# Extra matmuls into an idle PSUM bank in the TensorE schedule of the last gram rounds

A Trainium2 kernel in raw Bass, reviewed for correctness before it was run.

## The reference

~~~python
import numpy as np
import jax
import jax.numpy as jnp
def _softmax(x, axis=-1):
    return jax.nn.softmax(x, axis=axis)
def _gelu(x):
    return jax.nn.gelu(x, approximate=True)
def _silu(x):
    return jax.nn.silu(x)
def _sigmoid(x):
    return jax.nn.sigmoid(x)
def _layernorm(x, axis=-1, eps=1e-05):
    m = jnp.mean(x, axis=axis, keepdims=True)
    v = jnp.var(x, axis=axis, keepdims=True)
    return (x - m) / jnp.sqrt(v + eps)
def _scatter_add(tgt, idx, src, axis=0):
    return tgt.at[idx].add(src)
def _segment_sum(src, seg, n):
    return jax.ops.segment_sum(src, seg, n)
kernel_name = 'mk_dlrm_tower_d1_rec_r8_547c8e'
def setup_inputs(seed: int=0):
    np.random.seed(seed)
    _w = jnp.asarray
    def _rec_inputs():
        import jax
        import jax.numpy as jnp
        _tk = jax.random.key(seed)
        ids = jnp.stack([jax.random.randint(jax.random.fold_in(_tk, 200 + f), (512,), 0, v, jnp.int32) for f, v in enumerate([125000, 1000, 1000, 12500, 1000, 12500, 12500, 12500, 1250, 12500, 12500, 12500, 1250, 1250, 12500, 1250, 1000, 1000, 1000, 1250, 1000, 1000, 1250, 1250, 1000, 1000])], axis=1)
        tbl_0 = 0.05 * jax.random.normal(jax.random.fold_in(_tk, 500 + 0), (125000, 128), jnp.float32)
        tbl_1 = 0.05 * jax.random.normal(jax.random.fold_in(_tk, 500 + 1), (1000, 128), jnp.float32)
        tbl_2 = 0.05 * jax.random.normal(jax.random.fold_in(_tk, 500 + 2), (1000, 128), jnp.float32)
        tbl_3 = 0.05 * jax.random.normal(jax.random.fold_in(_tk, 500 + 3), (12500, 128), jnp.float32)
        tbl_4 = 0.05 * jax.random.normal(jax.random.fold_in(_tk, 500 + 4), (1000, 128), jnp.float32)
        tbl_5 = 0.05 * jax.random.normal(jax.random.fold_in(_tk, 500 + 5), (12500, 128), jnp.float32)
        tbl_6 = 0.05 * jax.random.normal(jax.random.fold_in(_tk, 500 + 6), (12500, 128), jnp.float32)
        tbl_7 = 0.05 * jax.random.normal(jax.random.fold_in(_tk, 500 + 7), (12500, 128), jnp.float32)
        tbl_8 = 0.05 * jax.random.normal(jax.random.fold_in(_tk, 500 + 8), (1250, 128), jnp.float32)
        tbl_9 = 0.05 * jax.random.normal(jax.random.fold_in(_tk, 500 + 9), (12500, 128), jnp.float32)
        tbl_10 = 0.05 * jax.random.normal(jax.random.fold_in(_tk, 500 + 10), (12500, 128), jnp.float32)
        tbl_11 = 0.05 * jax.random.normal(jax.random.fold_in(_tk, 500 + 11), (12500, 128), jnp.float32)
        tbl_12 = 0.05 * jax.random.normal(jax.random.fold_in(_tk, 500 + 12), (1250, 128), jnp.float32)
        tbl_13 = 0.05 * jax.random.normal(jax.random.fold_in(_tk, 500 + 13), (1250, 128), jnp.float32)
        tbl_14 = 0.05 * jax.random.normal(jax.random.fold_in(_tk, 500 + 14), (12500, 128), jnp.float32)
        tbl_15 = 0.05 * jax.random.normal(jax.random.fold_in(_tk, 500 + 15), (1250, 128), jnp.float32)
        tbl_16 = 0.05 * jax.random.normal(jax.random.fold_in(_tk, 500 + 16), (1000, 128), jnp.float32)
        tbl_17 = 0.05 * jax.random.normal(jax.random.fold_in(_tk, 500 + 17), (1000, 128), jnp.float32)
        tbl_18 = 0.05 * jax.random.normal(jax.random.fold_in(_tk, 500 + 18), (1000, 128), jnp.float32)
        tbl_19 = 0.05 * jax.random.normal(jax.random.fold_in(_tk, 500 + 19), (1250, 128), jnp.float32)
        tbl_20 = 0.05 * jax.random.normal(jax.random.fold_in(_tk, 500 + 20), (1000, 128), jnp.float32)
        tbl_21 = 0.05 * jax.random.normal(jax.random.fold_in(_tk, 500 + 21), (1000, 128), jnp.float32)
        tbl_22 = 0.05 * jax.random.normal(jax.random.fold_in(_tk, 500 + 22), (1250, 128), jnp.float32)
        tbl_23 = 0.05 * jax.random.normal(jax.random.fold_in(_tk, 500 + 23), (1250, 128), jnp.float32)
        tbl_24 = 0.05 * jax.random.normal(jax.random.fold_in(_tk, 500 + 24), (1000, 128), jnp.float32)
        tbl_25 = 0.05 * jax.random.normal(jax.random.fold_in(_tk, 500 + 25), (1000, 128), jnp.float32)
        _rk = jax.random.fold_in(_tk, 7)
        r_bottom_output = -0.000520686 + 1.00062 * jax.random.normal(jax.random.fold_in(_rk, 101), (512, 128), jnp.float32)
        W_top1 = 0.0456912 * jax.random.normal(jax.random.fold_in(_tk, 801), (479, 512), jnp.float32)
        W_top2 = 0.0441942 * jax.random.normal(jax.random.fold_in(_tk, 802), (512, 256), jnp.float32)
        W_top3 = 0.0625 * jax.random.normal(jax.random.fold_in(_tk, 803), (256, 1), jnp.float32)
        b_top1 = jnp.zeros((512,), jnp.float32)
        b_top2 = jnp.zeros((256,), jnp.float32)
        return (r_bottom_output, ids, tbl_0, tbl_1, tbl_2, tbl_3, tbl_4, tbl_5, tbl_6, tbl_7, tbl_8, tbl_9, tbl_10, tbl_11, tbl_12, tbl_13, tbl_14, tbl_15, tbl_16, tbl_17, tbl_18, tbl_19, tbl_20, tbl_21, tbl_22, tbl_23, tbl_24, tbl_25, W_top1, b_top1, W_top2, b_top2, W_top3)
    r_bottom_output, ids, tbl_0, tbl_1, tbl_2, tbl_3, tbl_4, tbl_5, tbl_6, tbl_7, tbl_8, tbl_9, tbl_10, tbl_11, tbl_12, tbl_13, tbl_14, tbl_15, tbl_16, tbl_17, tbl_18, tbl_19, tbl_20, tbl_21, tbl_22, tbl_23, tbl_24, tbl_25, W_top1, b_top1, W_top2, b_top2, W_top3 = _rec_inputs()
    def _L0_rec_setup():
        import jax, jax.numpy as jnp
        import numpy as np
        NUM_FEATURES = 27
        _TRIU_I, _TRIU_J = np.triu_indices(NUM_FEATURES, k=1)
        key = jax.random.key(seed)
        k1, k2 = jax.random.split(key)
        bottom_output = jax.random.normal(k1, (2048, 128), dtype=jnp.float32)
        embeddings = jax.random.normal(k2, (2048, 26, 128), dtype=jnp.float32)
        return {'bottom_output': bottom_output, 'embeddings': embeddings}
    _L0_rec_all = _L0_rec_setup()
    _L0_rec_in = {k: v for k, v in _L0_rec_all.items() if k in ()}
    del _L0_rec_all
    return {'r_bottom_output': r_bottom_output, 'ids': ids, 'tbl_0': tbl_0, 'tbl_1': tbl_1, 'tbl_2': tbl_2, 'tbl_3': tbl_3, 'tbl_4': tbl_4, 'tbl_5': tbl_5, 'tbl_6': tbl_6, 'tbl_7': tbl_7, 'tbl_8': tbl_8, 'tbl_9': tbl_9, 'tbl_10': tbl_10, 'tbl_11': tbl_11, 'tbl_12': tbl_12, 'tbl_13': tbl_13, 'tbl_14': tbl_14, 'tbl_15': tbl_15, 'tbl_16': tbl_16, 'tbl_17': tbl_17, 'tbl_18': tbl_18, 'tbl_19': tbl_19, 'tbl_20': tbl_20, 'tbl_21': tbl_21, 'tbl_22': tbl_22, 'tbl_23': tbl_23, 'tbl_24': tbl_24, 'tbl_25': tbl_25, 'W_top1': W_top1, 'b_top1': b_top1, 'W_top2': W_top2, 'b_top2': b_top2, 'W_top3': W_top3}
def reference(r_bottom_output, ids, tbl_0, tbl_1, tbl_2, tbl_3, tbl_4, tbl_5, tbl_6, tbl_7, tbl_8, tbl_9, tbl_10, tbl_11, tbl_12, tbl_13, tbl_14, tbl_15, tbl_16, tbl_17, tbl_18, tbl_19, tbl_20, tbl_21, tbl_22, tbl_23, tbl_24, tbl_25, W_top1, b_top1, W_top2, b_top2, W_top3):
    import jax
    import jax.numpy as jnp
    def _L0_rec_ref(bottom_output, embeddings):
        import jax, jax.numpy as jnp
        import numpy as np
        NUM_FEATURES = 27
        _TRIU_I, _TRIU_J = np.triu_indices(NUM_FEATURES, k=1)
        all_emb = jnp.concatenate([bottom_output[:, None, :], embeddings], axis=1)
        gram = jnp.einsum('bfd,bgd->bfg', all_emb, all_emb)
        return gram[:, _TRIU_I, _TRIU_J]
    e = jnp.stack([tbl_0[ids[:, 0]], tbl_1[ids[:, 1]], tbl_2[ids[:, 2]], tbl_3[ids[:, 3]], tbl_4[ids[:, 4]], tbl_5[ids[:, 5]], tbl_6[ids[:, 6]], tbl_7[ids[:, 7]], tbl_8[ids[:, 8]], tbl_9[ids[:, 9]], tbl_10[ids[:, 10]], tbl_11[ids[:, 11]], tbl_12[ids[:, 12]], tbl_13[ids[:, 13]], tbl_14[ids[:, 14]], tbl_15[ids[:, 15]], tbl_16[ids[:, 16]], tbl_17[ids[:, 17]], tbl_18[ids[:, 18]], tbl_19[ids[:, 19]], tbl_20[ids[:, 20]], tbl_21[ids[:, 21]], tbl_22[ids[:, 22]], tbl_23[ids[:, 23]], tbl_24[ids[:, 24]], tbl_25[ids[:, 25]]], axis=1)
    z = _L0_rec_ref(r_bottom_output, e)
    z = z.reshape(z.shape[0], -1)
    h = jnp.concatenate([z, r_bottom_output], axis=1)
    h = jnp.maximum(h @ W_top1 + b_top1, 0.0)
    h = jnp.maximum(h @ W_top2 + b_top2, 0.0)
    y = h @ W_top3
    return y
_drawn_inputs = setup_inputs
def setup_inputs(seed=0):
    import zlib
    import numpy as np
    out = dict(_drawn_inputs(seed))
    spreads = {'b_top1': (0.0, 0.1), 'b_top2': (0.0, 0.1)}
    factors = {}
    for name, (base, spread) in spreads.items():
        noise = np.random.default_rng([zlib.crc32(name.encode()), seed]).standard_normal(out[name].shape)
        drawn = base * np.exp(spread * noise) if base else spread * noise
        out[name] = jnp.asarray(drawn.astype(out[name].dtype))
    for name, factor in factors.items():
        out[name] = (out[name] * factor).astype(out[name].dtype)
    return out
~~~

## The kernel before

This version passed the check below.

~~~python
from contextlib import ExitStack
import concourse.bass as bass
from concourse import mybir
F32 = mybir.dt.float32
F32R = mybir.dt.float32r
I32 = mybir.dt.int32
I16 = mybir.dt.int16
ALU = mybir.AluOpType
ACT = mybir.ActivationFunctionType
B = 512
D = 128
TABLES = 26
NF = TABLES + 1
LANES = 128
TILES = B // LANES
Q = 4
QP = 32
FP = 28
U = LANES // Q
LOOKED_UP = [1, 2, 4, 8, 16, 17, 18, 20, 21, 24, 25]
LONG = [8]
NL = len(LOOKED_UP)
GATHERED = [i for i in range(TABLES) if i not in LOOKED_UP]
NG = len(GATHERED)
SLOTS = [i + 1 for i in GATHERED + LOOKED_UP] + [0]
GROUP = 4
GROUPS = [range(a, min(a + GROUP, NG)) for a in range(0, NG, GROUP)]
TURNS = len(GROUPS)
KP = 128
RUNS = (7, 9)
REST = (1000 - KP * RUNS[0], 1250 - KP * RUNS[1])
KCS = tuple(n + 1 for n in RUNS)
MAX_KC = max(KCS)
MAX_HALF = MAX_KC // 2
DELTAS = NF // 2
WRAP = NF - 1
ZG = 9
ZC = NF // ZG
ZK = ZG * DELTAS
H1, H2 = 512, 256
M1 = H1 // 128
UNIT = 16
UNITS = U // UNIT
STEPS = 8
STEP = U // STEPS
BANKS = 2
GPS = 2
TOP_FROM = 3
TOP = 3
LOOK = 4
WARM_UP = 3
WARM_ON = 2
OH_RING = 4
HL_RING = 2
RAW_RING = 4
FIRST = 4
FAR_RING = 3
def slot_of(j):
    return NG + j
def chunks(j):
    return KCS[1] if LOOKED_UP[j] in LONG else KCS[0]
def base_column(j):
    return 1 if LOOKED_UP[j] in LONG else 0
def looks(first, end, behind):
    order = []
    for j in range(first, end):
        if j + 1 < NL:
            order.append(("compare", j + 1, 0))
        order.append(("look", j, 0))
        if j in behind:
            order.append(("turn", *behind[j]))
    return order
def pairs(t):
    return [("pairs", t, c) for c in range(ZC)]
def l1(t, first=0):
    return [("l1", t, part) for part in range(first, 2 * ZC)]
def gram(t, first=0, end=STEPS):
    return [("gram", t, part) for part in range(first, end)]
BEHIND = {1: (0, 0), 2: (0, 1), 3: (0, 2), 4: (0, 3), 6: (1, 0), 7: (1, 1), 8: (1, 2), 9: (1, 3)}
AHEAD = [("compare", 0, 0)] + looks(0, NL - 7, BEHIND)
def last_l1():
    order = [("pairs", 3, 0), ("l2", 3, 0), ("l1", 3, 0), ("pairs", 3, 1), ("l1", 3, 1), ("pairs", 3, 2)]
    return order + l1(3, 2) + [("l2", 3, 1)]
def layer1(t, among, behind):
    return [("pairs", t, 0), ("pairs", t, 1), *among, ("l1", t, 0), ("l1", t, 1), ("pairs", t, 2), *behind, *l1(t, 2)]
GRAMS = [(looks(NL - 7, NL - 6, BEHIND), [("bottom", 0, 0), *gram(0, 0, 3)]),
         (looks(NL - 6, NL - 5, BEHIND), gram(0, 3, 6)),
         (looks(NL - 5, NL - 4, BEHIND), [*gram(0, 6, 8), *gram(1, 0, 1)]),
         (looks(NL - 4, NL - 3, BEHIND), [("bottom", 0, 1), *gram(1, 1, 4)]),
         (looks(NL - 3, NL - 2, BEHIND), [*gram(1, 4, 7), ("turn", 2, 0)]),
         (looks(NL - 2, NL - 1, BEHIND), [*gram(1, 7, 8), *layer1(0, [("bottom", 1, 0)], [("turn", 2, 1), ("turn", 2, 2)]), ("bottom", 1, 1)]),
         (looks(NL - 1, NL, BEHIND), [*layer1(1, [("bottom", 2, 0)], [("turn", 2, 3)]), *gram(2, 0, 2)])]
BETWEEN = [("l2", 0, 1), *gram(2, 2, 4), ("bottom", 2, 1), *gram(2, 4, 6), ("l2", 1, 1), *gram(2, 6, 8)]
LAST_GRAM = [([("turn", 3, 0), ("turn", 3, 1)], [("turn", 3, 3), *gram(3, 0, 3)]),
              (layer1(2, [("bottom", 3, 0)], [])[0:5], gram(3, 3, 6)),
              ([*layer1(2, [], [])[4:], ("turn", 3, 2)], gram(3, 6, 8))]
AFTER = [("l2", 2, 1), ("bottom", 3, 1), *last_l1()]
def in_rounds(segments):
    return [s for first, _ in segments for s in first] + [s for _, second in segments for s in second]
ORDER = AHEAD + in_rounds(GRAMS) + BETWEEN + in_rounds(LAST_GRAM) + AFTER
USES = [s for s in ORDER if s[0] in ("turn", "pairs")]
def bank(step, i, part=0):
    return USES.index((step, i, part)) % BANKS
def gram_bank(t, unit):
    return (UNITS * t + unit) % GPS
def top_bank(n):
    return TOP_FROM + (n + 1) % TOP
def look_bank(j):
    return j % LOOK
def spread_bank(j):
    return LOOK + j if j < 2 else look_bank(j)
def paired(j):
    return j % 2 == 1
def chunk_rows(j, c):
    return REST[base_column(j)] if c == chunks(j) - 1 else KP
def by_act(j):
    return LOOKED_UP[j] in LONG or paired(j) and j < NL - 1
def act_made(j):
    return sum(by_act(i) for i in range(j + 1))
def turn_count(t, g):
    return TURNS * t + g + 1
def tower(nc, bottom, ids, ids_t, ids_16, tables, w1, b1, w2, b2, w3, out):
    ctx = ExitStack()
    with ctx:
        def sb(name, shape, dt=F32):
            return ctx.enter_context(nc.sbuf_tensor(name, shape, dt))
        def sem(name):
            return ctx.enter_context(nc.semaphore(name))
        with (nc.sbuf_tensor("ids_b", [128, NL - FIRST, B], I16) as ids_b, nc.sbuf_tensor("far", [KP, FAR_RING, B], F32) as far,
              nc.sbuf_tensor("away", [KP, B], F32) as away, nc.sbuf_tensor("idt_h", [NL, B], I16) as idt_h,
              nc.sbuf_tensor("idt_i", [NL, B], I32) as idt_i, nc.sbuf_tensor("idt", [128, B], F32R) as idt,
              nc.sbuf_tensor("pick", [128, FIRST], F32R) as pick):
            pass
        gram = sb("gram", [128, 2, NF, U])
        pairs = sb("pairs", [128, NF - 1 + DELTAS, QP])
        zt = sb("zt", [ZK, 2, ZC, LANES])
        h1 = sb("h1", [128, 2, M1, LANES])
        z = sb("z", [128, NF * DELTAS])
        h2 = sb("h2", [128, H2])
        h2w = sb("h2w", [128, H2])
        y_col = sb("y_col", [LANES, TILES, QP])
        y_row = sb("y_row", [LANES, TILES, QP])
        ids_sb = sb("ids_sb", [128, TILES * TABLES], I32)
        bot = sb("bot", [128, B])
        rows = sb("rows", [128, TILES, NG, D])
        emb = sb("emb", [128, TILES, LANES, FP])
        raw = sb("raw", [KP, RAW_RING, MAX_KC * D])
        hi = sb("hi", [KP, HL_RING, MAX_KC * D], F32R)
        lo = sb("lo", [KP, HL_RING, MAX_KC * D], F32R)
        onehot = sb("onehot", [KP, OH_RING, MAX_HALF, B], F32R)
        row_i = sb("row_i", [KP, 2 * len(RUNS)], I32)
        scrap = sb("scrap", [KP, 1])
        row_f = sb("row_f", [KP, 2 * len(RUNS)])
        ident = sb("ident", [128, 128])
        w1z = sb("w1z", [ZK, ZC, H1])
        w1b = sb("w1b", [128, H1])
        w2_sb = sb("w2_sb", [128, M1, H2])
        w3_b = sb("w3_b", [128, H2])
        b1_sb = sb("b1_sb", [128, M1])
        b2_b = sb("b2_b", [128, H2])
        ring = ctx.enter_context(nc.psum_tensor("ring", [128, BANKS, 512], F32))
        acc = ctx.enter_context(nc.psum_tensor("acc", [128, TOP_FROM + TOP, 512], F32))
        ids_in = sem("ids_in")
        bot_in = sem("bot_in")
        w_in = sem("w_in")
        w1b_in = sem("w1b_in")
        first_raw_in = sem("first_raw_in")
        raw_in = [sem(f"raw_in{k}") for k in range(RAW_RING)]
        rows_in = [[sem(f"rows_in{t}_{g}") for g in range(TURNS)] for t in range(TILES)]
        out_done = sem("out_done")
        ident_set = sem("ident_set")
        ones_set = sem("ones_set")
        row_set = sem("row_set")
        row_ready = sem("row_ready")
        raw_clear = sem("raw_clear")
        hi_ready = sem("hi_ready")
        lo_ready = sem("lo_ready")
        idb_in = [sem(f"idb_in{k}") for k in range((NL - FIRST + 1) // 2)]
        idt_in = sem("idt_in")
        idt_zero = sem("idt_zero")
        idt_ready = sem("idt_ready")
        idt_stored = sem("idt_stored")
        pick_ready = sem("pick_ready")
        first_ready = sem("first_ready")
        ids_spread = sem("ids_spread")
        far_ready = sem("far_ready")
        away_ready = sem("away_ready")
        oh_dve = sem("oh_dve")
        oh_act = sem("oh_act")
        oh_used = sem("oh_used")
        emb_last = sem("emb_last")
        turned = sem("turned")
        emb_look = sem("emb_look")
        emb_bot = sem("emb_bot")
        emb_turned = sem("emb_turned")
        gram_done = sem("gram_done")
        cut_act = sem("cut_act")
        cut_dve = sem("cut_dve")
        pairs_ready = sem("pairs_ready")
        z_ready = sem("z_ready")
        pairs_done = sem("pairs_done")
        zt_ready = sem("zt_ready")
        l1_done = sem("l1_done")
        h1_ready = sem("h1_ready")
        l2_done = sem("l2_done")
        h2_ready = sem("h2_ready")
        y_zero = sem("y_zero")
        y_summed = sem("y_summed")
        y_ready = sem("y_ready")
        def l2_out(t):
            b = GPS if t < TILES - 1 else top_bank(2 * t - 1)
            return acc[:, b, 0:H2]
        block = ctx.enter_context(nc.Block())
        @block.sync
        def _(sp):
            def load_runs(j, c0, c1, landed):
                n = chunks(j) - 1
                table = tables[LOOKED_UP[j]][0:KP * n, :].rearrange("(p k) d -> p (k d)", k=n)
                sp.dma_start(raw[:, j % RAW_RING, c0 * D:c1 * D], table[:, c0 * D:c1 * D]).then_inc(landed, 16)
            def load_rest(j, landed):
                n = chunks(j) - 1
                sp.dma_start(raw[0:chunk_rows(j, n), j % RAW_RING, n * D:(n + 1) * D],
                             tables[LOOKED_UP[j]][KP * n:, :]).then_inc(landed, 16)
            def load_rows(j):
                load_runs(j, 0, chunks(j) - 1, raw_in[j % RAW_RING])
                load_rest(j, raw_in[j % RAW_RING])
            def load_ids(k):
                first, end = 2 * k, min(2 * k + 2, NL - FIRST)
                sp.dma_start(ids_b[:, first:end, :].rearrange("p j b -> p (j b)"),
                             ids_16[FIRST + first:FIRST + end, :].rearrange("j b -> (j b)").unsqueeze(0)
                             .broadcast_to([128, (end - first) * B])).then_inc(idb_in[k], 16)
            sp.dma_start(idt_i[:], ids_t).then_inc(idt_in, 16)
            load_runs(0, 0, chunks(0) // 2, first_raw_in)
            load_runs(0, chunks(0) // 2, chunks(0) - 1, raw_in[0])
            sp.wait_ge(raw_clear, RAW_RING)
            load_rest(0, raw_in[0])
            load_rest(1, raw_in[1])
            load_rows(2)
            load_rows(3)
            sp.wait_ge(idt_stored, 16)
            load_ids(0)
            for j in range(RAW_RING, NL):
                sp.wait_ge(lo_ready, 2 * (j - RAW_RING + 1))
                load_rows(j)
                if j % 2 and (j - 3) // 2 < len(idb_in):
                    load_ids((j - 3) // 2)
                if j == RAW_RING:
                    sp.dma_start(bot[:], bottom).then_inc(bot_in, 16)
            sp.wait_ge(oh_used, 2 * (NL - 2))
            sp.dma_start(w1b[:], w1[ZC * ZK:, :]).then_inc(w1b_in, 16)
            sp.dma_start(w1z[:], w1[0:ZC * ZK, :].rearrange("(c k) n -> k c n", c=ZC)).then_inc(w_in, 16)
            sp.dma_start(w2_sb[:], w2.rearrange("(c k) n -> k c n", c=M1)).then_inc(w_in, 16)
            sp.dma_start(w3_b[:], w3.broadcast_to([128, H2])).then_inc(w_in, 16)
            sp.dma_start(b1_sb[:], b1).then_inc(w_in, 16)
            sp.dma_start(b2_b[:], b2.broadcast_to([128, H2])).then_inc(w_in, 16)
            for t in range(TILES):
                sp.wait_ge(y_ready, t + 1)
                sp.dma_start(out[t * LANES:(t + 1) * LANES, :].rearrange("(q u) o -> q (u o)", q=Q),
                             y_row[0:LANES:QP, t, :]).then_inc(out_done, 16)
            sp.wait_ge(out_done, 16 * TILES)
        @block.gpsimd
        def _(pool):
            for a, n in enumerate(RUNS):
                nc.gpsimd.iota(row_i[:, a:a + 1], pattern=[[1, 1]], base=0, channel_multiplier=-n).then_inc(row_set, 1)
                b = len(RUNS) + a
                nc.gpsimd.iota(row_i[:, b:b + 1], pattern=[[1, 1]], base=KP * n, channel_multiplier=1 - n
                               ).then_inc(row_set, 1)
            pool.wait_ge(ones_set, 1)
            nc.gpsimd.affine_select(out=ident[:], in_=ident[:], compare_op=ALU.is_equal, fill=0.0, base=0,
                                    pattern=[[-1, 128]], channel_multiplier=1).then_inc(ident_set, 1)
            pool.wait_ge(ids_in, 16)
            for t in range(TILES):
                for g, slots in enumerate(GROUPS):
                    for slot in slots:
                        table = GATHERED[slot]
                        col = t * TABLES + table
                        nc.gpsimd.indirect_dma_start(
                            out=rows[:, t, slot, :], out_offset=None, in_=tables[table],
                            in_offset=bass.IndirectOffsetOnAxis(ap=ids_sb[:, col:col + 1], axis=0),
                        ).then_inc(rows_in[t][g], 16)
        @block.scalar
        def _(act):
            def split(j, half=0):
                if j >= HL_RING:
                    act.wait_ge(oh_used, 2 * (j - HL_RING + 1))
                if j == 0:
                    each = chunks(0) // 2 * D
                    act.wait_ge(raw_in[0] if half else first_raw_in, 32 if half else 16)
                    part = slice(half * each, (half + 1) * each)
                    nc.scalar.copy(hi[:, 0, part], raw[:, 0, part]).then_inc(hi_ready, 1)
                    return
                act.wait_ge(raw_in[j % RAW_RING], 32 * (j // RAW_RING + 1))
                nc.scalar.copy(hi[:, j % HL_RING, 0:chunks(j) * D], raw[:, j % RAW_RING, 0:chunks(j) * D]
                               ).then_inc(hi_ready, 2)
            def difference(j):
                if j < FIRST:
                    act.wait_ge(ids_spread, j + 1)
                    of = acc[0:KP, spread_bank(j), :]
                else:
                    act.wait_ge(idb_in[(j - FIRST) // 2], 16)
                    of = ids_b[0:KP, j - FIRST, :]
                if j >= FAR_RING:
                    act.wait_ge(oh_dve, 2 * (j - FAR_RING + 1))
                c = base_column(j)
                nc.scalar.activation(far[:, j % FAR_RING, :], of, ACT.Identity,
                                     bias=row_f[:, c:c + 1]).then_inc(far_ready, 1)
            act.dma_start(ids_sb[:], ids).then_inc(ids_in, 16)
            n = chunks(1) - 1
            act.dma_start(raw[:, 1, 0:n * D], tables[LOOKED_UP[1]][0:KP * n, :].rearrange("(p k) d -> p (k d)", k=n)
                          ).then_inc(raw_in[1], 16)
            act.wait_ge(row_ready, 1)
            nc.scalar.activation(scrap[:], row_f[:, 0:1], ACT.Abs)
            for step, t, part in ORDER:
                if step == "compare":
                    if t == 0:
                        difference(0)
                        act.wait_ge(idt_ready, 1)
                        act.dma_start(ids_16, idt_h[:]).then_inc(idt_stored, 16)
                        split(0, 0)
                        difference(1)
                        split(0, 1)
                    elif t < HL_RING:
                        split(t)
                    if by_act(t):
                        if act_made(t) > 1:
                            act.wait_ge(oh_act, act_made(t) - 1)
                        act.wait_ge(far_ready, t + 1)
                        nc.scalar.activation(away[:], far[:, t % FAR_RING, :], ACT.Abs).then_inc(away_ready, 1)
                        act.wait_ge(away_ready, act_made(t))
                        n = 2 * t
                        if n >= OH_RING:
                            act.wait_ge(oh_used, n - OH_RING + 1)
                        nc.scalar.activation(onehot[:, n % OH_RING, 0, :], away[:], ACT.Relu,
                                             bias=1.0, scale=-1.0).then_inc(oh_act, 1)
                    if 0 < t < NL - 1:
                        difference(t + 1)
                elif step == "look":
                    if t + HL_RING < NL:
                        split(t + HL_RING)
                    if t == NL - 1:
                        n = 2 if paired(t) else 1
                        first, b = slot_of(t + 1 - n), look_bank(t + 1 - n)
                        act.wait_ge(oh_used, 2 * (t + 1))
                        for a, e in ((0, 1), (1, TILES)):
                            nc.scalar.copy(emb[:, a:e, :, first:first + n],
                                           acc[:, b:b + n, a * LANES:e * LANES].rearrange("d j (t p) -> d t p j", p=LANES)
                                           ).then_inc(emb_last, 1)
                    elif paired(t):
                        first, b = slot_of(t - 1), look_bank(t - 1)
                        act.wait_ge(oh_used, 2 * (t + 1))
                        nc.scalar.copy(emb[:, :, :, first:first + 2],
                                       acc[:, b:b + 2, :].rearrange("d j (t p) -> d t p j", t=TILES)
                                       ).then_inc(emb_look, 2)
                    if t == RAW_RING + 2:
                        act.wait_ge(bot_in, 16)
                        nc.scalar.copy(emb[:, :, :, NF - 1].rearrange("d t (u q) -> d t q u", q=Q),
                                       bot[:].rearrange("d (t q u) -> d t q u", t=TILES, q=Q)).then_inc(emb_bot, 1)
                elif step == "turn":
                    act.wait_ge(turned, turn_count(t, part))
                    b = bank(step, t, part)
                    slots = GROUPS[part]
                    n = len(slots)
                    nc.scalar.copy(emb[:, t, :, slots[0]:slots[0] + n],
                                   ring[:, b, 0:n * LANES].rearrange("d (p f) -> d p f", f=n)
                                   ).then_inc(emb_turned, 1)
                elif step == "gram":
                    if part != STEPS // UNITS - 1:
                        continue
                    if t >= 2:
                        act.wait_ge(pairs_ready, 4 * (t - 1))
                    act.wait_ge(gram_done, t * UNITS + 1)
                    nc.scalar.copy(gram[:, t % 2, :, 0:UNIT].rearrange("p g u -> p u g"),
                                   acc[:, gram_bank(t, 0), 0:UNIT * NF].rearrange("p (u g) -> p u g", g=NF)
                                   ).then_inc(cut_act, 1)
                elif step == "pairs":
                    if t >= 2:
                        act.wait_ge(l1_done, 2 * (t - 1))
                    act.wait_ge(pairs_done, ZC * t + part + 1)
                    nc.scalar.copy(zt[:, t % 2, part, :], ring[0:ZK, bank(step, t, part), 0:LANES]
                                   ).then_inc(zt_ready, 1)
                elif step == "l1":
                    c, half = divmod(part, 2)
                    if c < ZC - 1:
                        continue
                    if t == 0:
                        act.wait_ge(w_in, 16 * 5)
                    if t >= 2:
                        act.wait_ge(l2_done, t - 1)
                    act.wait_ge(l1_done, 2 * t + half + 1)
                    for n in range(M1 // 2):
                        m = M1 // 2 * half + n
                        nc.scalar.activation(h1[:, t % 2, m, :], acc[:, top_bank(2 * t + half), n * LANES:(n + 1) * LANES],
                                             ACT.Relu, bias=b1_sb[:, m:m + 1]).then_inc(h1_ready, 1)
        @block.vector
        def _(dve):
            nc.vector.memset(ident[:], 1.0).then_inc(ones_set, 1)
            nc.vector.memset(idt[:].bitcast(F32), 0.0).then_inc(idt_zero, 1)
            dve.wait_ge(row_set, 2 * len(RUNS))
            nc.vector.tensor_copy(row_f[:], row_i[:]).then_inc(row_ready, 1)
            dve.wait_ge(ident_set, 1)
            nc.vector.tensor_copy(pick[:], ident[:, 0:FIRST]).then_inc(pick_ready, 1)
            for j in range(RAW_RING):
                n = chunks(j) - 1
                nc.vector.memset(raw[96:KP, j, n * D:(n + 1) * D], 0.0).then_inc(raw_clear, 1)
            nc.vector.memset(y_col[:], 0.0).then_inc(y_zero, 1)
            dve.wait_ge(idt_in, 16)
            dve.wait_ge(idt_zero, 1)
            nc.vector.tensor_copy(idt[0:NL, :], idt_i[:]).then_inc(first_ready, 1)
            nc.vector.tensor_copy(idt_h[:], idt_i[:]).then_inc(idt_ready, 1)
            def rest(t, half):
                start, end = half * chunks(t) // 2 * D, (half + 1) * chunks(t) // 2 * D
                dve.wait_ge(hi_ready, 2 * t + half + 1)
                if t >= HL_RING:
                    dve.wait_ge(oh_used, 2 * (t - HL_RING + 1))
                nc.vector.tensor_tensor(lo[:, t % HL_RING, start:end], raw[:, t % RAW_RING, start:end],
                                        hi[:, t % HL_RING, start:end].bitcast(F32),
                                        ALU.subtract).then_inc(lo_ready, 1)
            for step, t, part in ORDER:
                if step == "compare":
                    dve.wait_ge(far_ready, t + 1)
                    if t == 0:
                        dve.wait_ge(row_ready, 1)
                    for half in range(2):
                        n = 2 * t + half
                        if n >= OH_RING:
                            dve.wait_ge(oh_used, n - OH_RING + 1)
                        for k in range(1 if by_act(t) and half == 0 else 0, chunks(t) // 2):
                            c = half * chunks(t) // 2 + k
                            a = len(RUNS) + base_column(t)
                            row = row_f[:, a:a + 1] if c == chunks(t) - 1 else float(c)
                            ins = nc.vector.tensor_scalar(onehot[:, n % OH_RING, k, :], far[:, t % FAR_RING, :], row,
                                                          None, ALU.is_equal)
                        ins.then_inc(oh_dve, 1)
                        rest(t, half)
                elif step == "gram":
                    if part != STEPS - 1:
                        continue
                    if t >= 2:
                        dve.wait_ge(pairs_ready, 4 * (t - 1))
                    dve.wait_ge(gram_done, t * UNITS + 2)
                    nc.vector.tensor_copy(gram[:, t % 2, :, UNIT:2 * UNIT].rearrange("p g u -> p u g"),
                                          acc[:, gram_bank(t, 1), 0:UNIT * NF].rearrange("p (u g) -> p u g", g=NF)
                                          ).then_inc(cut_dve, 1)
                    dve.wait_ge(cut_dve, t + 1)
                    dve.wait_ge(cut_act, t + 1)
                    if t:
                        dve.wait_ge(z_ready, ZC * t)
                    def turn_pairs(start, end, first):
                        nc.vector.transpose(pairs[:, start:end, :], gram[:, t % 2, first:first + end - start, :]
                                            ).then_inc(pairs_ready, 1)
                    def pick_chunk(c, needs):
                        dve.wait_ge(pairs_ready, 4 * t + needs)
                        if t:
                            dve.wait_ge(pairs_done, ZC * (t - 1) + c + 1)
                        start = pairs[:, ZG * c, ZG * c:ZG * c + 1]
                        picked = bass.AP(start.tensor, start.offset, [list(start.ap[0]), [QP + 1, ZG], [QP, DELTAS]])
                        nc.vector.tensor_copy(z[:, c * ZK:(c + 1) * ZK].rearrange("p (g e) -> p g e", g=ZG), picked
                                              ).then_inc(z_ready, 1)
                    ends = [ZG * (c + 1) + DELTAS - 1 for c in range(ZC)]
                    turn_pairs(0, ends[0], 1)
                    pick_chunk(0, 1)
                    turn_pairs(ends[0], WRAP, ends[0] + 1)
                    turn_pairs(WRAP, ends[1], 0)
                    pick_chunk(1, 3)
                    turn_pairs(ends[1], ends[2], ends[1] - WRAP)
                    pick_chunk(2, 4)
                elif step == "l2":
                    if part == 0:
                        continue
                    if t == 0:
                        dve.wait_ge(w_in, 16 * 5)
                        dve.wait_ge(y_zero, 1)
                    if t:
                        dve.wait_ge(y_summed, t)
                    dve.wait_ge(l2_done, t + 1)
                    of = l2_out(t)
                    if t < TILES - 1:
                        nc.vector.tensor_tensor(h2[:], of, b2_b[:], ALU.add).then_inc(h2_ready, 1)
                        dve.wait_ge(h2_ready, t + 1)
                        of = h2[:]
                    nc.vector.scalar_tensor_tensor(h2w[:], of, 0.0, w3_b[:], ALU.max, ALU.mult,
                                                   accum_out=y_col[:, t, 0:1]).then_inc(y_summed, 1)
                    dve.wait_ge(y_summed, t + 1)
                    nc.vector.transpose(y_row[:, t, :], y_col[:, t, :]).then_inc(y_ready, 1)
        @block.tensor
        def _(pe):
            def wait_emptied(step, t, part=0):
                n = USES.index((step, t, part))
                if n < BANKS:
                    return
                was, i, g = USES[n - BANKS]
                if was == "turn":
                    pe.wait_ge(emb_turned, turn_count(i, g))
                elif was == "pairs":
                    pe.wait_ge(zt_ready, ZC * i + g + 1)
            def warm(count):
                for n in range(count):
                    nc.tensor.matmul(acc[:, look_bank(0), 0:LANES], ident[:], ident[:], start=True, stop=True)
            def run(steps):
                for step, t, part in steps:
                    if step == "compare":
                        if t > 0:
                            continue
                        pe.wait_ge(pick_ready, 1)
                        pe.wait_ge(first_ready, 1)
                        for n in range(FIRST):
                            nc.tensor.matmul(acc[:, spread_bank(n), :], pick[:, n:n + 1].broadcast_to([128, 128]), idt[:],
                                             start=True, stop=True).then_inc(ids_spread, 1)
                        warm(WARM_ON)
                    elif step == "look":
                        if t >= LOOK:
                            pe.wait_ge(emb_look, (t - LOOK) // 2 * 2 + 2)
                        for half in range(2):
                            n = 2 * t + half
                            pe.wait_ge(oh_dve, n + 1)
                            pe.wait_ge(hi_ready, n + 1)
                            for part_of in (hi, lo):
                                if part_of is lo:
                                    pe.wait_ge(lo_ready, n + 1)
                                each = chunks(t) // 2
                                for i in range(each):
                                    k = (i + 1) % each if half == 0 and by_act(t) else i
                                    c = each * half + k
                                    rows_of = chunk_rows(t, c)
                                    if part_of is hi and c == 0 and by_act(t):
                                        pe.wait_ge(oh_act, act_made(t))
                                    mm = nc.tensor.matmul(acc[:, look_bank(t), :], part_of[0:rows_of, t % HL_RING, c * D:(c + 1) * D],
                                                          onehot[0:rows_of, n % OH_RING, k, :],
                                                          start=(half == 0 and i == 0 and part_of is hi),
                                                          stop=(half == 1 and i == each - 1 and part_of is lo))
                            mm.then_inc(oh_used, 1)
                    elif step == "turn":
                        wait_emptied(step, t, part)
                        slots, b = GROUPS[part], bank(step, t, part)
                        pe.wait_ge(rows_in[t][part], 16 * len(slots))
                        turn = ring[:, b, 0:len(slots) * LANES].rearrange("d (p f) -> d p f", f=len(slots))
                        for n, slot in enumerate(slots):
                            mm = nc.tensor.transpose(turn[:, :, n], rows[:, t, slot, :],
                                                     ident[:])
                        mm.then_inc(turned, 1)
                    elif step == "gram":
                        unit, rest = divmod(part, STEPS // UNITS)
                        if part == 0:
                            if t == 0:
                                pe.wait_ge(emb_bot, 1)
                            pe.wait_ge(emb_last, min(t + 1, 2))
                            pe.wait_ge(emb_turned, turn_count(t, TURNS - 1))
                        n = UNITS * t + unit
                        if n >= GPS and rest == 0:
                            i, half = divmod(n - GPS, UNITS)
                            pe.wait_ge(cut_dve if half else cut_act, i + 1)
                        for k in range(rest * STEP, (rest + 1) * STEP):
                            for q in range(Q):
                                one = emb[:, t, Q * (UNIT * unit + k) + q, 0:NF]
                                mm = nc.tensor.matmul(acc[QP * q:QP * q + NF, gram_bank(t, unit), k * NF:(k + 1) * NF],
                                                      one, one, start=True, stop=True)
                        if rest == STEPS // UNITS - 1:
                            mm.then_inc(gram_done, 1)
                    elif step == "pairs":
                        wait_emptied(step, t, part)
                        pe.wait_ge(z_ready, ZC * t + part + 1)
                        nc.tensor.transpose(ring[0:ZK, bank(step, t, part), 0:LANES],
                                            z[:, part * ZK:(part + 1) * ZK], ident[:]).then_inc(pairs_done, 1)
                    elif step == "bottom":
                        if (t, part) == (0, 0):
                            pe.wait_ge(w1b_in, 16)
                        n = 2 * t + part
                        if n == TOP - 1:
                            pe.wait_ge(emb_last, 2)
                        if n >= TOP:
                            pe.wait_ge(h1_ready, M1 // 2 * (n - TOP + 1))
                        for m in range(M1 // 2):
                            c = M1 // 2 * part + m
                            nc.tensor.matmul(acc[:, top_bank(n), m * LANES:(m + 1) * LANES], w1b[:, c * 128:(c + 1) * 128],
                                             bot[:, t * LANES:(t + 1) * LANES], start=(m == 0), stop=False)
                    elif step == "l1":
                        c, half = divmod(part, 2)
                        if t == 0 and part == 0:
                            pe.wait_ge(w_in, 16 * 5)
                        if half == 0:
                            pe.wait_ge(zt_ready, ZC * t + c + 1)
                        for n in range(M1 // 2):
                            m = M1 // 2 * half + n
                            mm = nc.tensor.matmul(acc[:, top_bank(2 * t + half), n * LANES:(n + 1) * LANES],
                                                  w1z[:, c, m * 128:(m + 1) * 128], zt[:, t % 2, c, :],
                                                  start=False, stop=(n == M1 // 2 - 1 and c == ZC - 1))
                        if c == ZC - 1:
                            mm.then_inc(l1_done, 1)
                    elif step == "l2":
                        last = t == TILES - 1
                        if part == 0:
                            pe.wait_ge(h1_ready, M1 * t)
                            nc.tensor.matmul(l2_out(t), ident[:, 0:1].broadcast_to([128, 128]), b2_b[:], start=True, stop=False)
                            continue
                        if t == 0:
                            pe.wait_ge(w_in, 16 * 5)
                            pe.wait_ge(emb_last, 2)
                        elif not last:
                            pe.wait_ge(h2_ready, t)
                        for k in range(M1):
                            pe.wait_ge(h1_ready, M1 * t + k + 1)
                            mm = nc.tensor.matmul(l2_out(t), h1[:, t % 2, k, :], w2_sb[:, k, :],
                                                  start=(k == 0 and not last), stop=(k == M1 - 1))
                        mm.then_inc(l2_done, 1)
            pe.wait_ge(ident_set, 1)
            warm(WARM_UP)
            def rounds(segments):
                with pe.Fori(0, 2) as again:
                    for first, second in segments:
                        with pe.If(again == 0):
                            run(first)
                        with pe.Else():
                            run(second)
            run(AHEAD)
            rounds(GRAMS)
            run(BETWEEN)
            rounds(LAST_GRAM)
            run(AFTER)
def pair_rows():
    rows = []
    for g in range(NF):
        for delta in range(1, DELTAS + 1):
            i, j = sorted((SLOTS[g], SLOTS[(g + delta) % NF]))
            rows.append(i * (2 * NF - i - 1) // 2 + j - i - 1)
    return rows
def kernel(**inputs):
    import numpy as np
    import concourse.bacc as bacc
    from concourse.bass_utils import run_bass_kernel_spmd
    nc = bacc.Bacc("TRN2", target_bir_lowering=False, num_devices=1)
    arrays = {}
    def given(name, array):
        array = np.ascontiguousarray(array)
        arrays[name] = array
        return nc.dram_tensor(name, array.shape, mybir.dt.from_np(array.dtype), kind="ExternalInput").ap()
    w1 = np.asarray(inputs["W_top1"])
    order = pair_rows() + list(range(NF * DELTAS, w1.shape[0]))
    ids = np.asarray(inputs["ids"]).reshape(TILES, Q, U, TABLES).transpose(0, 2, 1, 3).reshape(TILES, LANES, TABLES)
    bottom_d = given("bottom_t", np.asarray(inputs["r_bottom_output"]).T)
    ids_d = given("ids", ids.transpose(1, 0, 2).reshape(LANES, TILES * TABLES))
    ids_t_d = given("ids_t", ids.reshape(B, TABLES).T[LOOKED_UP])
    ids_16_d = nc.dram_tensor("ids_16", (NL, B), I16, kind="Internal").ap()
    tables_d = [given(f"tbl_{i}", inputs[f"tbl_{i}"]) for i in range(TABLES)]
    w1_d = given("w1", w1[order])
    b1_d = given("b1", np.asarray(inputs["b_top1"]).reshape(M1, 128).T)
    w2_d = given("w2", inputs["W_top2"])
    b2_d = given("b2", np.asarray(inputs["b_top2"]).reshape(1, H2))
    w3_d = given("w3", np.asarray(inputs["W_top3"]).reshape(1, H2))
    out_d = nc.dram_tensor("out", (B, 1), F32, kind="ExternalOutput").ap()
    tower(nc, bottom_d, ids_d, ids_t_d, ids_16_d, tables_d, w1_d, b1_d, w2_d, b2_d, w3_d, out_d)
    return run_bass_kernel_spmd(nc, [arrays], core_ids=[0]).results[0]["out"]
~~~

## The change

TensorE can go idle around the end of the first round of `LAST_GRAM`, and its clock may fall back before the last gram. The change adds a schedule step, `("warm", 3, 8)`, after the last transposes of that round. On TensorE it issues eight identity matmuls whose results nobody uses, into the top-layer bank that the last layer-2 sum takes later. A wait on `h1_ready` holds them until ScalarE has emptied that bank.

~~~diff
--- before.py
+++ after.py
@@ -92,9 +92,9 @@
          (looks(NL - 1, NL, BEHIND), [*layer1(1, [("bottom", 2, 0)], [("turn", 2, 3)]), *gram(2, 0, 2)])]
 BETWEEN = [("l2", 0, 1), *gram(2, 2, 4), ("bottom", 2, 1), *gram(2, 4, 6), ("l2", 1, 1), *gram(2, 6, 8)]
 LAST_GRAM = [([("turn", 3, 0), ("turn", 3, 1)], [("turn", 3, 3), *gram(3, 0, 3)]),
               (layer1(2, [("bottom", 3, 0)], [])[0:5], gram(3, 3, 6)),
-              ([*layer1(2, [], [])[4:], ("turn", 3, 2)], gram(3, 6, 8))]
+              ([*layer1(2, [], [])[4:], ("turn", 3, 2), ("warm", 3, 8)], gram(3, 6, 8))]
 AFTER = [("l2", 2, 1), ("bottom", 3, 1), *last_l1()]
 def in_rounds(segments):
     return [s for first, _ in segments for s in first] + [s for _, second in segments for s in second]
 ORDER = AHEAD + in_rounds(GRAMS) + BETWEEN + in_rounds(LAST_GRAM) + AFTER
@@ -537,8 +537,12 @@
                         for n, slot in enumerate(slots):
                             mm = nc.tensor.transpose(turn[:, :, n], rows[:, t, slot, :],
                                                      ident[:])
                         mm.then_inc(turned, 1)
+                    elif step == "warm":
+                        pe.wait_ge(h1_ready, M1 * t)
+                        for n in range(part):
+                            nc.tensor.matmul(acc[:, top_bank(2 * t - 1), 0:LANES], ident[:], ident[:], start=True, stop=True)
                     elif step == "gram":
                         unit, rest = divmod(part, STEPS // UNITS)
                         if part == 0:
                             if t == 0:
~~~

## The check

The check is the build for the chip, then a run in the instruction-level simulator with its race detector on. The run must end, and the outputs must be finite and agree with the reference within bounds. The ways it can end:

A. it passes
B. a data race: two accesses to the same memory (SBUF, PSUM or DRAM) that nothing orders, a PSUM bank conflict among them
C. a semaphore race: a wait that different increments can meet, or an increment or clear that is not ordered with a wait and can change what the wait sees
D. deadlock or hang: instructions wait on each other for ever, whether the build finds the cycle, the simulator stops, or the run times out
E. NaN or inf turns up in an output or on the way
F. wrong values: finite, but they differ from the reference by more than the check allows
G. a read of memory that was never written or still holds another tile's data, or an access out of bounds
H. the build refuses the kernel: no space, an operand or instruction that the hardware rules do not allow, or a check of the builder such as low-precision accumulation
I. the chip stops the program with an error

## The review, before the run

**Target bank.** `top_bank(2 * t - 1)` with t=3 is `top_bank(5)` = 3 + 6 % 3 = 3. For n = 0..7, `top_bank` gives 4, 5, 3, 4, 5, 3, 4, 5, so bank 3 holds n=2 and n=5. It also holds `l2_out(3)`, which uses the same expression. `acc` has six banks, so index 3 is in range. The looks also used bank 3, but they finished before `BETWEEN`.

**Write after read.** The last data in bank 3 before the new step is n=5, that is t=2, half=1. ScalarE reads it in the two Relu activations, each with `.then_inc(h1_ready, 1)`. Only ScalarE raises `h1_ready`, four per tile, so 12 is reached when the second activation of that half completes. The new `pe.wait_ge(h1_ready, M1 * t)` waits for 4 × 3 = 12, so both reads are over. `("l2", 3, 0)` already uses the same wait for the same bank. Tile 3's increments need later TensorE work, so they cannot meet this wait in place of tile 2's.

**Open accumulation groups.** The Trainium skill's PSUM page says a starting matmul clears the written-bits of its whole bank in the quadrants it touches. So every group open at this point matters.
- `("bottom", 3, 0)` has run with `stop=False`; it is n=6, bank 4, and is untouched.
- `("bottom", 3, 1)` is n=7, bank 5, and comes later.
- n=5 in bank 3 closed with part 5 of `l1(2, 2)`, before the new step.
- Layer 2 of tile 2 uses bank 2, and the gram of tile 3 uses banks 0 and 1.

No live partial sum is in bank 3.

**Leftover values.** The warm matmuls leave 8 × overwritten identity values in columns 0:128. `("l2", 3, 0)` then writes columns 0:256 with `start=True`, clearing the bits and overwriting. `("l2", 3, 1)` accumulates on that with `start=False`. VectorE reads bank 3 only after `l2_done` reaches 4. The identity never enters the result. Both writers are TensorE in program order, as with `warm(WARM_ON)` followed by look 0 in bank 0.

**Deadlock, the least trusted place.** TensorE now blocks before `("turn", 3, 3)` and gram 3, so nothing ScalarE needs for increment 12 may lie behind that point.
- The two slices `[0:5]` and `[4:]` of `layer1(2, …)` together issue all pairs and all six l1 parts of tile 2 before the step. `l1_done` therefore reaches 6, which is ScalarE's wait for half 1.
- ScalarE's `l2_done >= t - 1` is 1, met by `("l2", 0, 1)` in `BETWEEN`.
- ScalarE's earlier waits in its order include `turned` for turns (3,0) and (3,1), and `pairs_done` up to 9. All are issued earlier by TensorE.
- VectorE's `z_ready` up to 9 rests on gram 2, cut in `BETWEEN`, and on layer 2 of tiles 0 and 1, already issued.
- `("turn", 3, 2)` stands before the step on TensorE and after l1 on ScalarE. It does not gate `h1_ready`.

No cycle exists.

**Trips.** The step is in the first list of its segment, under `pe.If(again == 0)`, so it runs once. It increments nothing, so no count shifts.

**Other engines and indices.** `ORDER` feeds ScalarE and VectorE too, but neither has a branch for "warm", so they skip it. `USES` keeps only "turn" and "pairs", so `bank()` and `wait_emptied` are unchanged.

**Operands.** `ident` was waited for with `pe.wait_ge(ident_set, 1)` and is not rewritten. The 128×128 fp32 matmul has the form already used by `warm`. The string "warm" does not collide with that function, and the loop's `n` is local to the step.

**PSUM conflict.** While the eight matmuls run, ScalarE can be on the ring bank for turn (3,2). VectorE has no work in bank 3.

Chances: A 96%, B 1%, C 0.5%, D 1%, E 0.2%, F 0.5%, G 0.3%, H 0.4%, I 0.1%.

Forecast: A.

## The result

The version passed the check.

## An earlier try

An earlier version of this change failed with a data race:

~~~text
PsumBankConflict: PSUM bank conflict (core 0): Activation READ(acc) and the earlier PE WRITE(acc) both use PSUM bank 5, partitions 0-31, and nothing orders them: the earlier instruction is PE instruction #705 and engine Activation is only synchronized with PE instructions through #693. Two engines may not access one 2048-byte PSUM bank within the same 32-partition quadrant at the same time, reads included and whether or not their bytes overlap (here partitions 0-127 on PE and 0-127 on Activation): the bank is one single-ported RAM per partition and the hardware does not arbitrate. On trn2 the NEFF runs to completion and NRT reports TRAINIUM_NC_ERROR_TYPE_PSUM_COLLISION (NRT_EXEC_COMPLETED_WITH_ERR, code 1004), a colliding read can return corrupted data and a colliding Activation or DVE write is mostly dropped; measured for every pairing of a PE write, an Activation read or write and a DVE read or write in one block, clean across quadrants and across banks. Order the two with a semaphore wait, or put them on different banks. (neuron-cc's scheduler fences such pairs, in a pass concourse does not run; Tile serializes the accesses to each PSUM bank.)
[cut]
~~~

From that version to this one:

~~~diff
--- before.py
+++ after.py
@@ -539,7 +539,7 @@
                                                      ident[:])
                         mm.then_inc(turned, 1)
                     elif step == "warm":
-                        pe.wait_ge(h1_ready, M1 * (t - 1))
+                        pe.wait_ge(h1_ready, M1 * t)
                         for n in range(part):
                             nc.tensor.matmul(acc[:, top_bank(2 * t - 1), 0:LANES], ident[:], ident[:], start=True, stop=True)
                     elif step == "gram":
~~~

## Which parts matter

Each of these was run through the same check:

- the change without its part at lines 96 to 96 (from `([*layer1(2, [], [])[4:], ("turn", 3, 2)], gram(3, 6, 8))]`) of the kernel before: passed the check
- the change without its part at lines 541 to 541 (from `elif step == "gram":`) of the kernel before: passed the check

## Why

**What the change adds.** TensorE runs eight matmuls of `ident` by `ident` into `acc[:, top_bank(2 * t - 1), 0:LANES]`. With t = 3 this is `top_bank(5)`, which is `TOP_FROM` 3 plus 6 % 3, so bank 3 of `acc`. Nothing reads the results.

**The earlier reads of that bank decide it.** The last useful contents are tile 2, half 1. ScalarE empties them with two Relu activations, each ending in `.then_inc(h1_ready, 1)`. Every tile adds four, so those two are increments 11 and 12. The step waits with `pe.wait_ge(h1_ready, M1 * t)`, which is 12, so both reads are complete before the first warm matmul.

**The earlier try shows the slip.** It waited for `M1 * (t - 1)`, which is 8. That reaches no further than the end of tile 1. TensorE had already waited for 8 in `("l2", 1, 1)` in `BETWEEN`, through `pe.wait_ge(h1_ready, M1 * t + k + 1)` with t = 1 and k = 3, so the wait held nothing back.

The tool reported `Activation READ(acc) and the earlier PE WRITE(acc) both use PSUM bank 5`. If `ring` occupies the first two banks, as the allocation order suggests, bank 5 is `acc` bank 3.

The message says ScalarE was synchronised only through PE instruction #693, while the write was #705. The gap of twelve fits four transposes of `("turn", 3, 2)` and eight warm matmuls after the last layer-1 matmul, if only such instructions are numbered. ScalarE's `l1_done` wait orders its read after layer 1 and says nothing about a write that follows. Only the threshold changed between the two versions.

**Open sums elsewhere.** `start=True` clears written-bits over the whole bank in the quadrants written. The partial sum of `("bottom", 3, 0)` is open at that moment, in `top_bank(6)` = 4. Bank 3 holds no open sum: its group closed with part 5 of `l1(2, 2)`. Aiming the step at bank 4 would have destroyed that open sum; this was not run.

**The later use.** `("l2", 3, 0)` takes bank 3 with `start=True` over columns 0:256, so the identity values are overwritten before `("l2", 3, 1)` accumulates. Both are TensorE in program order. VectorE reads only after `dve.wait_ge(l2_done, t + 1)`, which is 4.

**No deadlock.** In TensorE's order, all six layer-1 parts of tile 2 precede the step: the `[0:5]` slice gives parts 0 and 1, the `[4:]` slice gives parts 2 to 5. So `l1_done` reaches 6, which is what ScalarE needs for increments 11 and 12. ScalarE also handles `("turn", 3, 2)` only after them. Placed ahead of those parts, the same wait would block TensorE on work behind it; not run.

**Counts and dispatch.** The step raises no semaphore and stands in a first list, under `pe.If(again == 0)`, so it runs once. `USES` filters on "turn" and "pairs", so no ring bank moves. The run without the `elif` branch passed: an unknown step name falls through every engine's chain. The run without the schedule entry passed too, so the branch alone is inert.

**Not settled.** No run gives a time, so whether the added matmuls help is unknown. No intermediate threshold between 8 and 12 was run.

## On a chip

The pass does not show whether eight matmuls at this point keep the TensorE clock up or merely cost time. The Trainium skill's TensorE page says the clock follows a free-running activity window of about 3.4 µs, so the effect can vary from run to run; no chip run or timing is shown.

## The review in hindsight

The forecast of a pass was right. The deciding step was the paragraph "Write after read": it worked out that bank 3 last held tile 2, half 1, counted four increments per tile, and matched "4 × 3 = 12" to the second activation of that half. That is the very number the earlier try had wrong, at 8.

Checking that 12 could be reached was the necessary companion. The review did so by joining the two slices of `layer1(2, …)` and finding all six layer-1 parts ahead of the step on TensorE.

The review called deadlock the least trusted place, and gave a data race the same 1%. The earlier try, with its lower threshold, failed on the write-after-read order on the bank instead. For the version reviewed, both were closed with lines.

## What to carry to other kernels

A matmul whose result is thrown away is still a PSUM write: find the last access to its bank by each other engine and check that what TensorE has waited for, directly or through another engine, covers it (here increment 12 of `h1_ready`, not the previous tile's 8). On a semaphore that only counts up, a wait whose threshold the engine has already waited for adds no order. Then check that the increments waited for do not depend on work the waiting engine issues later, and that no open accumulation group lives in the bank, because a starting matmul clears written-bits over the whole bank in the quadrants it writes.
